# A change to a kernel

A Trainium2 kernel in raw Bass. Each change is traced through the code before it is run; then its result is given, and at the end why.

## The inputs

From the reference program:

~~~python
kernel_name = 'mk_metaformer_d2_conv_nhwc128_r2_1d9582'
~~~

The reference program's inputs, by name, type and shape:

~~~text
x: float32 [1, 128, 128, 64]
L0_conv_mask: float32 [1, 128, 128]
L0_conv_gamma: float32 [64]
L0_conv_beta: float32 [64]
L0_conv_Wq: float32 [64, 128]
L0_conv_Wk: float32 [64, 128]
L0_conv_Wv: float32 [64, 128]
L0_conv_Wb: float32 [64, 4]
L0_conv_Wu: float32 [64, 128]
L0_conv_bu: float32 [128]
L0_conv_Wo: float32 [128, 64]
L0_conv_bo: float32 [64]
L0_ffn_W: float32 [64, 64]
L0_ffn_V: float32 [64, 64]
L0_ffn_gamma: float32 [64]
L0_ffn_beta: float32 [64]
L1_conv_in_w: float32 [256, 64]
L1_conv_conv_w: float32 [128, 4]
L1_conv_conv_b: float32 [128]
L1_conv_x_w: float32 [36, 128]
L1_conv_dt_w: float32 [128, 4]
L1_conv_dt_b: float32 [128]
L1_conv_A_log: float32 [128, 16]
L1_conv_D: float32 [128]
L1_conv_out_w: float32 [64, 128]
L1_ffn_router_w: float32 [64, 8]
L1_ffn_router_b: float32 [8]
L1_ffn_expert_w: float32 [8, 64, 64]
L1_ffn_expert_b: float32 [8, 64]
~~~

## The kernel

This version passes the check below. Parts that the changes do not touch are left out, as marked.

~~~python
import numpy as np
from contextlib import ExitStack
import concourse.bass as bass
from concourse import mybir
F32 = mybir.dt.float32
BF16 = mybir.dt.bfloat16
I32 = mybir.dt.int32
ACT = mybir.ActivationFunctionType
ALU = mybir.AluOpType
AX = mybir.AxisListType
S = 128
Q = 128
D = 64
T = S * Q
GR = 4
# ... lines 16 to 20 left out
def need(eng, sem, count):
    if not (isinstance(count, int) and count <= 0):
        eng.wait_ge(sem, count)
class Chain:
    def __init__(self, eng, sem):
        self.eng, self.sem, self.n = eng, sem, 0
    def __call__(self, ins):
        self.n += 1
        ins.then_inc(self.sem, 1)
# ... lines 30 to 34 left out
class Core:
    def __init__(self, nc, ctx):
        self.nc, self.used = nc, []
        def sb(name, shape, dt=F32):
            return ctx.enter_context(nc.sbuf_tensor(name, shape, dt))
        self.x = sb("x_tok", [Q, S, D])
        self.ident = sb("ident", [128, 128])
        self.one = sb("one_col", [128, 1])
    def sem(self, name):
        self.used.append(self.nc.alloc_semaphore(name=name))
        return self.used[-1]
# ... lines 46 to 49 left out
def identity_stage(nc, c):
    with ExitStack() as ctx:
# ... lines 52 to 55 left out
        def _(pool):
            nc.gpsimd.memset(c.ident[:, :], 0.0).then_inc(blank, 1)
# ... lines 58 to 62 left out
def norm_stage(nc, c, name, var_scale, var_add, evacuate, halves=1, twice=False, load=None, more_loads=None,
               more_sets=None, before=None, use=None, keep=None):
    CR, RING = 8, 4
# ... lines 66 to 70 left out
    with ExitStack() as ctx:
        def sb(n, shape):
            return ctx.enter_context(nc.sbuf_tensor(name + n, shape, F32))
# ... lines 74 to 78 left out
        ps = ctx.enter_context(nc.psum_tensor(name + "_ps", [128, RING, GT], F32))
        sem = lambda n: c.sem(name + n)
        summed, centred, squared, spread, rooted, inverted, scaled, turned, taken, set_, more = (
            sem("_" + n) for n in ("summed", "centred", "squared", "spread", "rooted", "inverted", "scaled", "turned",
                                   "taken", "set", "more"))
        loaded = [sem("_loaded%d" % j) for j in range(RING)] if load is not None else None
# ... lines 85 to 90 left out
        def run(eng, step):
            def body(i, has):
                for j in range(RING):
                    step(i, i * RING + j, j, has(j))
            body(0, lambda j: lambda lag: lag <= j)
            body(1, lambda j: lambda lag: lag <= RING + j)
            with eng.Fori(2, NCH // RING) as i:
                body(i, lambda j: lambda lag: True)
            for d in range(LAGS):
                step(None, NCH + d, d, lambda lag: LAGS >= lag > d)
# ... lines 101 to 119 left out
        def _(dve):
            def step(i, k, j, has):
# ... lines 122 to 126 left out
                if has(2):
                    dve.wait_ge(rooted, k - 1)
                    need(dve, scaled, k - 2 - RING + 1)
                    nc.vector.reciprocal(std[:, (j - 2) % RING, :], std[:, (j - 2) % RING, :]).then_inc(inverted, 1)
# ... lines 131 to 141 left out
        def _(act):
            def step(i, k, j, has):
# ... lines 144 to 147 left out
                if has(1):
# ... lines 149 to 151 left out
                    nc.scalar.activation(std[:, b, :], squares[:, b, :], ACT.Sqrt, bias=add[:, :],
                                         scale=var_scale / D).then_inc(rooted, 1)
# ... lines 154 to 165 left out
        def _(pool):
            def step(i, k, j, has):
                if has(2):
# ... lines 169 to 175 left out
                    nc.gpsimd.tensor_tensor(out[:, b, :, 0:wide, :], src.to_broadcast(shape) if twice else src, rstd,
                                            ALU.mult).then_inc(scaled, 1)
# ... lines 178 to 181 left out
            if more_sets is not None:
                pool.wait_ge(scaled, NCH)
                pool.wait_ge(set_, (2 if wide == 1 else 1) + more_sets(set_))
        @block.tensor
        def _(pe):
            def step(i, k, j, has):
                if has(2):
                    slot = (j - 2) % RING
                    pe.wait_ge(scaled, k - 1)
                    for b in range(GPC):
                        need(pe, taken, (k - 2) * GPC + b - RING + 1)
                        bank = ps[:, ((j - 2) * GPC + b) % RING, :]
                        for r in range(GR):
                            ins = nc.tensor.transpose(bank[:, r * Q:(r + 1) * Q],
                                                      out[:, slot, b * GR + r, :, :].rearrange("q a d -> q (a d)"),
                                                      c.ident[:, :])
                        ins.then_inc(turned, 1)
# ... lines 199 to 208 left out
def attention_stage(nc, c, A, x_in):
    with ExitStack() as ctx:
        def sb(name, shape, dt=F32):
            return ctx.enter_context(nc.sbuf_tensor(name, shape, dt))
# ... lines 213 to 253 left out
        with ExitStack() as bctx:
# ... lines 255 to 268 left out
            pb = bctx.enter_context(nc.sbuf_tensor("at_pb", [Q, HEADS, S], F32))
            psb = bctx.enter_context(nc.psum_tensor("at_psb", [128, HEADS, 128], F32))
# ... lines 271 to 275 left out
            def _(pe):
# ... lines 277 to 280 left out
                for h in range(HEADS):
                    ins = nc.tensor.transpose(psb[:, h, :], pb[:, h, :], c.ident[:, :])
                ins.then_inc(turned, 1)
            @block.scalar
            def _(act):
                act.wait_ge(paired, S)
                nc.scalar.copy(pb[:, :, :], pairs[:, :, :].rearrange("v q h -> v h q")).then_inc(copied, 1)
# ... lines 288 to 313 left out
def attention_rows(nc, c, xT, xg, wq, wk, wvu, wo, bo_all, maskT, bias):
    with ExitStack() as ctx:
        def sb(name, shape, dt=F32):
            return ctx.enter_context(nc.sbuf_tensor(name, shape, dt))
# ... lines 318 to 320 left out
        gate = sb("ar_gate", [128, GR, 128])
# ... lines 322 to 330 left out
        ps_p = ctx.enter_context(nc.psum_tensor("ar_psp", [128, GT], F32))
        ps_v = ctx.enter_context(nc.psum_tensor("ar_psv", [128, 512], F32))
        ps_t = ctx.enter_context(nc.psum_tensor("ar_pst", [128, 512], F32))
# ... lines 334 to 339 left out
        sem = lambda n: c.sem("ar_" + n)
# ... lines 341 to 360 left out
        def _(pe):
            def project(g, k, which, pair):
# ... lines 363 to 376 left out
            def turn(r, j):
                pe.wait_ge(exped, r + 1)
                need(pe, e_taken, r)
                for h in range(HEADS):
                    ins = nc.tensor.transpose(ps_t[:, h * 128:(h + 1) * 128], ex[:, j % 2, h, :], c.ident[:, :])
                ins.then_inc(e_turned, 1)
            def attend(r, j):
# ... lines 384 to 387 left out
                for h in range(HEADS):
                    ins = nc.tensor.matmul(o_v[:, h, :], lhsT=exT[:, j % 2, h * 128:(h + 1) * 128],
                                           rhs=va[:, j, h, :], start=True, stop=True)
                ins.then_inc(o_made, 1)
            def turn_output(r, j):
                pe.wait_ge(scaled, r + 1)
                need(pe, o_taken, r)
                nc.tensor.transpose(o_t, og2[:, j % 2, :], c.ident[:, :]).then_inc(o_turned, 1)
# ... lines 396 to 419 left out
        def _(dve):
# ... lines 421 to 441 left out
            def normalise(r, j):
# ... lines 443 to 446 left out
                nc.vector.tensor_tensor(og2[:, b, :].rearrange("p (h c) -> p h c", h=HEADS),
                                        og[:, b, :].rearrange("p (h c) -> p h c", h=HEADS),
                                        rs[:, b, :].rearrange("p (h a) -> p h a", a=1).to_broadcast([128, HEADS, HC]),
                                        ALU.mult).then_inc(scaled, 1)
# ... lines 451 to 484 left out
        def _(act):
            def take(g, k, which):
                act.wait_ge(g_proj, 2 * g + which + 1)
                need(act, scored, GR * (g - 1))
                if which == 0:
                    for h in range(HEADS):
                        p = slice(HC * h, HC * (h + 1))
                        ins = nc.scalar.activation(qd[p, k, :, h, :], ps_p[p, :].rearrange("p (j v) -> p j v", j=GR),
                                                   ACT.Copy, scale=SCALE)
                else:
                    ins = nc.scalar.copy(kT[:, k, :], ps_p[:, :])
                ins.then_inc(g_taken, 1)
            def values(r, j):
                act.wait_ge(vu_made, r + 1)
                need(act, o_made, r - 3)
                nc.scalar.copy(va[:, j, :, 0:HC], ps_v[:, 0:128].rearrange("p (h c) -> p h c", h=HEADS)).then_inc(v_taken, 1)
                need(act, gated, r - 3)
                nc.scalar.activation(gate[:, j, :], ps_v[:, 128:256], ACT.Tanh, scale=0.5).then_inc(g_made, 1)
            def take_turned(r, j):
                act.wait_ge(e_turned, r + 1)
                need(act, o_made, r - 1)
                nc.scalar.copy(exT[:, j % 2, :], ps_t[:, :]).then_inc(e_taken, 1)
            def take_output(r, j):
                act.wait_ge(o_turned, r + 1)
                need(act, y_made, r - 1)
                nc.scalar.copy(ogT[:, j % 2, :], o_t).then_inc(o_taken, 1)
            def exponentiate(r, j):
                act.wait_ge(shifted, r + 1)
                need(act, e_turned, r - 1)
                nc.scalar.activation(ex[:, j % 2, :, :], sc[:, j, :, :], ACT.Exp).then_inc(exped, 1)
# ... lines 515 to 529 left out
def recurrence_stage(nc, c, W, V, gamma, beta):
# ... lines 531 to 534 left out
    with ExitStack() as ctx:
        def sb(name, shape, dt=F32):
            return ctx.enter_context(nc.sbuf_tensor(name, shape, dt))
# ... lines 538 to 554 left out
        with ExitStack() as bctx:
# ... lines 556 to 558 left out
            ps = bctx.enter_context(nc.psum_tensor("rn_psw", [128, 2, 512], F32))
# ... lines 560 to 589 left out
            def _(pe):
                pe.wait_ge(loaded, 128)
                nc.tensor.transpose(pt[:, 0:128], wd[:, :], c.ident[:, :])
                nc.tensor.transpose(pt[:, 128:256], vd[:, :], c.ident[:, :]).then_inc(turned, 1)
# ... lines 594 to 605 left out
                nc.tensor.transpose(pt[:, 0:128], wd[:, :], c.ident[:, :]).then_inc(turned, 1)
# ... lines 607 to 637 left out
        with ExitStack() as sctx:
# ... lines 639 to 656 left out
            def _(pe):
# ... lines 658 to 662 left out
                drive(pe, 0, 0, first=True).then_inc(summed, 1)
# ... lines 664 to 682 left out
                nc.tensor.transpose(pf[0:1, 0:128], worst[:, :], c.ident[:, :]).then_inc(worst_turned, 1)
# ... lines 684 to 743 left out
        with ExitStack() as octx:
            ring = octx.enter_context(nc.sbuf_tensor("rn_ring", [128, 2, GR, Q], F32))
            ps = octx.enter_context(nc.psum_tensor("rn_pso", [128, 2, GR, 2, D], F32))
# ... lines 747 to 750 left out
            cs = Q // L * GR
            @block.scalar
            def _(act):
                def group(g, k):
                    need(act, turned, g - 1)
                    nc.scalar.copy(ring[:, k, :, :].rearrange("p b (c j) -> p (b c) j", j=L),
# ... lines 757 to 763 left out
            def _(pe):
                def group(g, k):
                    pe.wait_ge(copied, g + 1)
                    need(pe, added, 2 * (g - 1))
                    for j in range(GR):
                        ins = nc.tensor.transpose(ps[:, k, j, :, :].rearrange("p a d -> p (a d)"),
                                                  ring[:, k, j, :], c.ident[:, :])
                    ins.then_inc(turned, 1)
# ... lines 772 to 781 left out
                        dve.wait_ge(turned, g + 1)
                        for half in range(2):
                            rows = c.x[:, bass.ds(g * GR + half * (S // 2), GR), :]
                            nc.vector.tensor_tensor(rows, rows, ps[:, k, :, half, :], ALU.add).then_inc(added, 1)
                dve.wait_ge(added, 2 * groups)
INNER, STATES, RANK, TAPS = 128, 16, 4, 4
# ... lines 788 to 801 stand in the diff
            return ctx.enter_context(nc.sbuf_tensor(name, shape, dt))
        k = dict(
            taps=sb("ss_taps", [128, 2, 2, INNER]),
            z=sb("ss_wz", [D, INNER]), bc=sb("ss_wbc", [INNER, BCW]), dt=sb("ss_wdt", [INNER, INNER]),
            out=sb("ss_wout", [INNER, D]), cb=sb("ss_cb", [INNER, 1]), db=sb("ss_db", [INNER, 1]),
            dd=sb("ss_D", [INNER, 1]), dg=sb("ss_dg", [INNER, INNER]), A=sb("ss_A", [INNER, STATES]),
            sel=sb("ss_sel", [3 * STATES, STATES], BF16))
        zero = sb("ss_zero", [D, PAD + 1])
        with ExitStack() as wctx:
            def wsb(name, shape, dt=F32):
                return wctx.enter_context(nc.sbuf_tensor(name, shape, dt))
            inx, inz = wsb("sw_inx", [INNER, D]), wsb("sw_inz", [INNER, D])
            cw, xw, dtw = wsb("sw_cw", [INNER, TAPS]), wsb("sw_xw", [RANK + BCW, INNER]), wsb("sw_dtw", [RANK, INNER])
            al, ow = wsb("sw_al", [INNER, STATES]), wsb("sw_ow", [D, INNER])
            tp = wsb("sw_tp", [INNER, 2, 2, 2, D])
            ps = wctx.enter_context(nc.psum_tensor("sw_ps", [128, 4, 512], F32))
            sem = lambda s: c.sem("sw_" + s)
            loaded, cleared, scaled, turned, copied, exped = (sem(s) for s in ("loaded", "cleared", "scaled",
# ... lines 820 to 822 left out
            def _(sp):
                n = 0
                with nc.allow_non_contiguous_dma(reason="512 weights"):
                    for dst, src in ((inx[:, :], W["in_w"][0:INNER, :]), (inz[:, :], W["in_w"][INNER:2 * INNER, :]),
# ... lines 827 to 835 left out
            def _(pool):
# ... lines 837 to 839 left out
                for part, at in enumerate((0, STATES, 2 * STATES)):
                    nc.gpsimd.affine_select(out=k["sel"][:, :], in_=k["sel"][:, :], compare_op=ALU.not_equal,
                                            fill=1.0, base=-at, pattern=[[-1, STATES]],
# ... lines 843 to 845 left out
            def _(act):
                act.wait_ge(loaded, 160)
                nc.scalar.activation(al[:, :], al[:, :], ACT.Exp).then_inc(exped, 1)
            @block.vector
            def _(dve):
                dve.wait_ge(loaded, 160)
                order = (((3, 2), (1, 0)), ((2, 3), (0, 1)))
                for way in range(2):
                    for pair in range(2):
                        for half in range(2):
                            tap = order[way][pair][half]
                            nc.vector.tensor_scalar(tp[:, way, pair, half, :], inx[:, :], cw[:, tap:tap + 1], None,
                                                    ALU.mult).then_inc(scaled, 1)
# ... lines 859 to 867 left out
                nc.vector.tensor_copy(k["bc"][:, :], ps[:, 1, 256 + RANK:256 + RANK + BCW]).then_inc(copied, 1)
                nc.vector.tensor_copy(k["dt"][:, :], ps[:, 2, 0:128]).then_inc(copied, 1)
                nc.vector.tensor_scalar(k["dg"][:, :], c.ident[:, :], k["dd"][:, :], None, ALU.mult).then_inc(copied, 1)
                dve.wait_ge(copied, 10)
            @block.tensor
            def _(pe):
                pe.wait_ge(scaled, 8)
                for way in range(2):
                    for pair in range(2):
                        nc.tensor.transpose(ps[:, 0, (2 * way + pair) * 128:(2 * way + pair + 1) * 128],
                                            tp[:, way, pair, :, :].rearrange("p a d -> p (a d)"), c.ident[:, :])
                nc.tensor.transpose(ps[0:D, 1, 0:128], inz[:, :], c.ident[:, :])
                nc.tensor.transpose(ps[:, 1, 128:128 + D], ow[:, :], c.ident[0:D, 0:D])
                nc.tensor.transpose(ps[:, 1, 256:256 + RANK + BCW], xw[:, :], c.ident[0:RANK + BCW, 0:RANK + BCW])
                nc.tensor.matmul(ps[:, 2, 0:128], lhsT=xw[0:RANK, :], rhs=dtw[:, :], start=True,
                                 stop=True).then_inc(turned, 1)
        with ExitStack() as nctx:
            SLOTS = 4
            turned_n = nctx.enter_context(nc.sbuf_tensor("ss_turned", [D, SLOTS, GT], F32))
            kept = [c.sem("ss_kept%d" % j) for j in range(SLOTS)]
            edged = c.sem("ss_edged")
            def evacuate(g, ps, slot, turn):
                need(nc.scalar, kept[slot], turn if isinstance(turn, int) and turn <= 0 else 16 * turn)
                return nc.scalar.copy(turned_n[:, slot, :], ps[0:D, :])
            def keep(sp, taken):
                with nc.allow_non_contiguous_dma(reason="the zeros beside the first and the last token"):
                    for at in (0, T + PAD + 1):
                        sp.dma_start(nd[:, at:at + PAD + 1 - (at > 0)], zero[:, 0:PAD + 1 - (at > 0)]).then_inc(edged, 16)
                for g in range(NG):
                    sp.wait_ge(taken, g + 1)
                    sp.dma_start(nd[:, PAD + 1 + g * GT:PAD + 1 + (g + 1) * GT],
                                 turned_n[:, g % SLOTS, :]).then_inc(kept[g % SLOTS], 16)
                sp.wait_ge(edged, 32)
                for j in range(SLOTS):
                    sp.wait_ge(kept[j], 16 * (NG // SLOTS))
            norm_stage(nc, c, "ss_n", 1.0, 1e-6, evacuate, keep=keep)
        for way in range(2):
            scan_direction(nc, c, nd, k, way, y_scratch, rows[way], split[way])
def scan_direction(nc, c, nd, k, way, y_scratch, rows, split):
# ... lines 907 to 913 stand in the diff
        def sem(name):
            return c.sem(N + name)
        ns = sb("n", [128, 2, TC + 2 * PAD])
        xc, dt, dtx = sb("xc", [128, 2, TC]), sb("dt", [128, 2, TC]), sb("dtx", [128, 2, TC])
        bcs = sb("bcs", [3 * STATES, 2, TC], BF16)
        brow = sb("brow", [BCW, TC])
        flat, rest = sb("flat", [128, FLAT]), sb("rest", [128, FLAT])
        parts = sb("parts", [128, 3, FLAT], BF16)
# ... lines 922 to 931 stand in the diff
        bank = lambda name: ctx.enter_context(nc.psum_tensor(N + name, [128, TC], F32))
        p_u = [bank("pu0"), bank("pu1")]
        p_y, p_p = bank("py"), bank("pp")
        b_made, v_injected, g_injected, v_decayed, g_decayed, scanned, kept, read, summed, half_summed = (
            sem(s) for s in ("b_made", "v_inj", "g_inj", "v_dec", "g_dec", "scanned", "kept", "read", "summed",
                             "half_summed"))
        (conv, conv_taken, z_made, z_copied, z_taken, dt_made, relu_made, abs_made, e_made, u_made, log_made, lost_made,
         sum_made, dt_summed, dt_done, dtx_done, bc_made, y_taken, y_joined, y_gated, projected,
         x_done, y_stored, y_loaded, zeroed) = (
            sem(s) for s in ("conv", "conv_t", "z", "z_c", "z_t", "dt", "relu", "abs", "e", "u", "log", "lost",
                             "sum", "dt_s", "dt_d", "dtx", "bc", "y_t", "y_j", "y_g",
# ... lines 943 to 952 stand in the diff
            return (n, par, s) if s < U else (n + 1, 1 - par, s - U)
# ... lines 954 to 961 stand in the diff
                    unit(n, par, s, first, last)
                    for at, step in prepare:
                        if at == s and not last:
                            step(n + 1, 1 - par)
                    for at, step in tail:
                        if at == s and not first:
                            step(n - 1, 1 - par, last)
                    for at, step in own:
                        if at == s:
                            step(n, par, last)
            for _, step in prepare:
                step(0, 0)
            chunk(0, 0, first=True)
            chunk(1, 1)
            with eng.Fori(1, NC // 2 - 1) as i:
                chunk(2 * i, 0)
                chunk(2 * i + 1, 1)
            chunk(NC - 2, 0)
            chunk(NC - 1, 1, last=True)
        @block.tensor
# ... lines 982 to 991 stand in the diff
                        ins.then_inc(z_made, 1)
                return step
# ... lines 994 to 1001 stand in the diff
                        at = PAD + off + hf.start
                        ins = nc.tensor.matmul(p_p[:, hf], lhsT=k["taps"][:, way, pair, :],
                                               rhs=ns[:, par, at:at + HALF], start=(pair == 0), stop=(pair == 1))
                    if hf.start:
                        ins.then_inc(conv, 1)
# ... lines 1007 to 1013 stand in the diff
                    if hf.start:
                        ins.then_inc(dt_made, 1)
                return step
            def in_out(hf):
                def step(m, par):
                    pe.wait_ge(conv_taken, m + 1)
                    ins = nc.tensor.matmul(p_p[0:BCW, hf], lhsT=k["bc"][:, :], rhs=xc[:, par, hf], start=True, stop=True)
# ... lines 1021 to 1026 stand in the diff
                need(pe, scanned, n * U + s - 1)
                for hf in halves:
                    ins = nc.tensor.matmul(p_u[s % 2][:, hf],
                                           lhsT=k["sel"][:, s:s + 1].to_broadcast([3 * STATES, 128]),
                                           rhs=bcs[:, par, hf], start=True, stop=True)
                ins.then_inc(b_made, 1)
            def total(n, par, s):
                if s == 0:
                    if back:
                        need(pe, y_gated, n)
                        pe.wait_ge(y_loaded, 16 * (n + 1))
                        for hf in halves:
                            ins = nc.tensor.matmul(p_y[:, hf], lhsT=c.ident[:, :], rhs=yf[:, hf], start=True, stop=False)
                        ins.then_inc(y_joined, 1)
                    else:
                        need(pe, y_taken, 2 * n)
                    for hf in halves:
                        nc.tensor.matmul(p_y[:, hf], lhsT=k["dg"][:, :], rhs=xc[:, par, hf], start=not back, stop=False)
                pe.wait_ge(read, n * U + s + 1)
                for hf in halves:
                    ins = nc.tensor.matmul(p_y[:, hf], lhsT=c.ident[:, :], rhs=hc[:, s % RING, hf],
                                           start=False, stop=(s == U - 1))
                    if s == U - 1 and not hf.start:
                        ins.then_inc(half_summed, 1)
# ... lines 1051 to 1058 stand in the diff
                    ins = nc.tensor.matmul(p_p[:, j * D:(j + 1) * D], lhsT=yo[:, j * Q:(j + 1) * Q],
                                           rhs=k["out"][:, :], start=True, stop=True)
                ins.then_inc(projected, 1)
            def unit(n, par, s, first, last):
                if first and s == 0 and s in BY_V:
                    spread_b(0, 0, 0)
# ... lines 1065 to 1079 stand in the diff
                total(NC - 1, 1, s)
            if back:
                project(NC - 1, 1, True)
        @block.scalar
        def _(act):
            def take_z(m, par, last):
                act.wait_ge(z_made, m + 1)
                need(act, y_gated, m - 1)
                nc.scalar.copy(zs[:, par, :], p_p[:, :]).then_inc(z_copied, 1)
            def silu_x(m, par):
                act.wait_ge(conv, m + 1)
                need(act, summed, U * (m - 2) + 1)
                need(act, dtx_done, m - 1)
                nc.scalar.activation(xc[:, par, :], p_p[:, :], ACT.Silu, bias=k["cb"][:, :]).then_inc(conv_taken, 1)
            def silu_z(m, par, last):
                act.wait_ge(z_copied, m + 1)
                nc.scalar.activation(zs[:, par, :], zs[:, par, :], ACT.Silu).then_inc(z_taken, 1)
            def exp_log_tables(*_):
                nc.scalar.preload_act_table_set("natural_log_exp_and_others")
            def softplus_relu(m, par):
                act.wait_ge(dt_made, m + 1)
                need(act, dt_summed, m)
                nc.scalar.activation(tc[:, :], p_p[:, :], ACT.Relu, bias=k["db"][:, :]).then_inc(relu_made, 1)
            def softplus_abs(m, par):
                need(act, lost_made, m)
                nc.scalar.activation(ta[:, :], p_p[:, :], ACT.Abs, bias=k["db"][:, :]).then_inc(abs_made, 1)
            def softplus_exp(m, par):
                act.wait_ge(abs_made, m + 1)
                act.wait_ge(relu_made, m + 1)
                nc.scalar.activation(p_p[:, :], ta[:, :], ACT.Exp, scale=-1.0).then_inc(e_made, 1)
            def softplus_one(m, par):
                act.wait_ge(e_made, m + 1)
                nc.scalar.activation(ta[:, :], p_p[:, :], ACT.Identity, bias=c.one[:, :]).then_inc(u_made, 1)
            def softplus_log(m, par):
                act.wait_ge(u_made, m + 1)
                need(act, sum_made, m)
# ... lines 1116 to 1122 stand in the diff
                act.wait_ge(bc_made, m + 1)
                need(act, r_stored, 16 * m)
# ... lines 1125 to 1130 stand in the diff
                src = rows[bass.ds(m, 1), 0:STATES, :].rearrange("a r (b t) -> (a r b) t", t=FLAT)
                nc.scalar.dma_start(flat[:, :], src).then_inc(f_loaded, 16)
            def part_high(m, par):
                act.wait_ge(f_loaded, 16 * (m + 1))
                need(act, p_stored, 16 * m)
                nc.scalar.copy(parts[:, 0, :], flat[:, :]).then_inc(high, 1)
            def part_middle(m, par):
                act.wait_ge(remained, m + 1)
                nc.scalar.copy(parts[:, 1, :], rest[:, :]).then_inc(middle, 1)
            def store_parts(m, par):
                act.wait_ge(lowest, m + 1)
                dst = split[bass.ds(m, 1), :, :, :].rearrange("a k s (b t) -> (a s b) k t", t=FLAT)
                nc.scalar.dma_start(dst, parts[:, :, :]).then_inc(p_stored, 16)
            def load_parts(m, par):
                act.wait_ge(p_stored, 16 * (m + 1))
                need(act, b_made, NV * (m - 1))
# ... lines 1147 to 1165 stand in the diff
                nc.scalar.copy(yo[:, halves[0]], p_y[:, halves[0]]).then_inc(y_taken, 1)
                act.wait_ge(summed, U * (m + 1))
# ... lines 1168 to 1193 stand in the diff
                take_y(NC - 1, 1, True)
        @block.gpsimd
        def _(pool):
            def linear_and_log(m, par):
                pool.wait_ge(relu_made, m + 1)
                pool.wait_ge(log_made, m + 1)
# ... lines 1200 to 1204 left out
                nc.gpsimd.tensor_tensor(rest[:, :], flat[:, :], parts[:, 0, :], ALU.subtract).then_inc(remained, 1)
            def part_low(m, par):
                pool.wait_ge(middle, m + 1)
                pool.wait_ge(remained, m + 1)
                nc.gpsimd.tensor_tensor(parts[:, 2, :], rest[:, :], parts[:, 1, :], ALU.subtract).then_inc(lowest, 1)
            def inject(n, par, s):
# ... lines 1211 to 1219 stand in the diff
                pool.wait_ge(scanned, n * U + s + 1)
                need(pool, summed, n * U + s + 1 - RING)
                nc.gpsimd.tensor_tensor(hc[:, s % RING, :], h[:, s % RING, :], cc[:, s % C_RING, :],
                                        ALU.mult).then_inc(read, 1)
            def unit(n, par, s, first, last):
                if first and s == 0:
                    for j in range(INJECT_AHEAD):
                        if j in BY_G:
                            inject(0, 0, j)
                m, mpar, ms = after(n, par, s + INJECT_AHEAD)
                if ms in BY_G and not (last and s + INJECT_AHEAD >= U):
                    inject(m, mpar, ms)
                if s:
                    read_c(n, s - 1)
                elif not first:
                    read_c(n - 1, U - 1)
            nc.gpsimd.memset(state[:, :], 0.0).then_inc(zeroed, 1)
            run(pool, unit, [(7, part_rest), (9, linear_and_log), (10, part_low)])
            read_c(NC - 1, U - 1)
        @block.vector
        def _(dve):
            def lost(m, par):
                dve.wait_ge(u_made, m + 1)
                dve.wait_ge(e_made, m + 1)
                nc.vector.scalar_tensor_tensor(out=p_p[:, :], in0=ta[:, :], scalar=1.0, in1=p_p[:, :],
                                               op0=ALU.subtract, op1=ALU.subtract).then_inc(lost_made, 1)
            def step_sum(m, par):
                dve.wait_ge(sum_made, m + 1)
                dve.wait_ge(lost_made, m + 1)
                nc.vector.tensor_tensor(p_p[:, :], tc[:, :], p_p[:, :], ALU.subtract).then_inc(dt_summed, 1)
            def dt_x(m, par):
                dve.wait_ge(dt_done, m + 1)
                need(dve, v_injected, NV * (m - 1))
                need(dve, g_injected, NG_ * (m - 1))
                nc.vector.tensor_tensor(dtx[:, par, :], p_p[:, :], xc[:, par, :], ALU.mult).then_inc(dtx_done, 1)
            def gate(m, par, last):
                need(dve, projected, m)
                dve.wait_ge(z_taken, m + 1)
                dve.wait_ge(summed, U * (m + 1))
                nc.vector.tensor_tensor(yo[:, :], p_y[:, :], zs[:, par, :], ALU.mult).then_inc(y_gated, 1)
            def add_x(m, par, last):
                dve.wait_ge(projected, m + 1)
                rows = TC // Q
                xr = c.x[:, bass.ds(m * -rows + (NC - 1) * rows, rows), :]
                nc.vector.tensor_tensor(xr, xr, p_p[:, 0:rows * D].rearrange("p (r d) -> p r d", d=D),
                                        ALU.add).then_inc(x_done, 1)
            def inject(n, par, s):
                if s == BY_V[0]:
                    dve.wait_ge(dtx_done, n + 1)
                dve.wait_ge(b_made, n * NV + BY_V.index(s) + 1)
                nc.vector.tensor_tensor(p_u[s % 2][:, :], p_u[s % 2][:, :], dtx[:, par, :],
                                        ALU.mult).then_inc(v_injected, 1)
            def unit(n, par, s, first, last):
                if first and s == 0 and s in BY_V:
# ... lines 1274 to 1285 stand in the diff
                    dve.wait_ge(g_injected, n * NG_ + r + 1)
                    dve.wait_ge(g_decayed, n * NG_ + r + 1)
                    decays, inputs = p_u[s % 2][:, :], dbx[:, r % B_RING, :]
                nc.vector.tensor_tensor_scan(out=flow(h[:, s % RING, :]), data0=flow(decays), data1=flow(inputs),
                                             initial=state[:, s:s + 1], op0=ALU.mult, op1=ALU.add).then_inc(scanned, 1)
                m, mpar, ms = after(n, par, s + 1)
                if ms in BY_V and not (last and s == U - 1):
# ... lines 1293 to 1299 stand in the diff
        @block.sync
        def _(sp):
            def load_n(m):
                if m >= 2:
                    sp.wait_ge(conv, m - 1)
                    if back:
                        sp.wait_ge(z_made, m - 1)
                W_ = TC + 2 * PAD
# ... lines 1308 to 1310 left out
            def spread_row(dst, m, row, spread):
                src = rows[m, row, :].rearrange("(a t) -> a t", a=1).to_broadcast([128, TC])
                sp.dma_start(dst, src).then_inc(spread, 16)
            def spread_c(n, s):
                if s == 0:
                    sp.wait_ge(r_stored, 16 * (n + 1))
                need(sp, read, n * U + s + 1 - C_RING)
                spread_row(cc[:, s % C_RING, :], n, STATES + s, c_spread[s % C_RING])
            def spread_b(n, s):
# ... lines 1320 to 1327 stand in the diff
            def load_y(n):
                need(sp, y_joined, n)
                sp.dma_start(yf[:, :], y_scratch[:, base(n):base(n) + TC]).then_inc(y_loaded, 16)
            def chunk(n, first=False, last=False):
                for s in range(U):
                    if s == 8 and not first and not back:
                        store_y(n - 1)
                    if s == 10 and back and not last:
                        load_y(n + 1)
                    m, _, ms = after(n, 0, s + 4)
                    if ms in BY_G and m < NC:
                        spread_b(m, ms)
                    spread_c(n, s)
                    if s == 11 and n + 2 < NC:
# ... lines 1342 to 1344 left out
            if back:
                load_y(0)
            for s in range(4):
                if s in BY_G:
                    spread_b(0, s)
            chunk(0, first=True)
            for n in range(1, NC - 1):
                chunk(n)
            chunk(NC - 1, last=True)
            if not back:
                store_y(NC - 1)
                sp.wait_ge(y_stored, 16 * NC)
EXPERTS = 8
def experts_stage(nc, c, W, out):
    SLOTS = 4
    with ExitStack() as ctx:
        def sb(name, shape, dt=F32):
            return ctx.enter_context(nc.sbuf_tensor(name, shape, dt))
# ... lines 1363 to 1365 left out
        wt = sb("ex_wt", [Q, S, EXPERTS])
# ... lines 1367 to 1374 left out
        routes = rctx.enter_context(nc.psum_tensor("er_ps", [Q, S, EXPERTS], F32))
# ... lines 1376 to 1410 left out
        def rsb(name, shape):
            return rctx.enter_context(nc.sbuf_tensor(name, shape, F32))
# ... lines 1413 to 1417 left out
        sem = lambda n: c.sem("er_" + n)
# ... lines 1419 to 1435 left out
        def _(act):
            act.wait_ge(shifted, 1)
            nc.scalar.activation(e[:, :, :], p[:, :, :], ACT.Exp).then_inc(exped, 1)
# ... lines 1439 to 1466 left out
        with ExitStack() as ectx:
            hw = ectx.enter_context(nc.sbuf_tensor("ee_hw", [Q, GR, 1 + EXPERTS, D], F32))
            ps = ectx.enter_context(nc.psum_tensor("ee_ps", [Q, GR, EXPERTS, D], F32))
# ... lines 1470 to 1492 left out
            def _(act):
                def carry(g):
                    for j in range(GR):
                        r = g * GR + j
                        need(act, summed, r - GR + 1)
                        nc.scalar.copy(hw[:, j, 0:1, :], c.x[:, bass.ds(r, 1), :]).then_inc(carried, 1)
# ... lines 1499 to 1580 left out
~~~

## The check

Each version is built for the chip and then run in the instruction-level simulator with its race detector on. The run must end, and the outputs must be finite and agree with the reference within bounds. A version can fail by a data race, a semaphore race, a deadlock, NaN or inf, wrong values, a read of memory that it has not written, or a refusal by the build. The simulator fills memory that was never written with NaN and refuses most reads of bytes that still belong to an earlier tile.

## Change 1, to the kernel above

~~~diff
--- before.py
+++ after.py
@@ -788,14 +788,17 @@
 TC = 1024
 HALF = TC // 2
 RING = 4
-C_RING, B_RING, DECAY_RING = 4, 3, 5
-DECAY_AHEAD, INJECT_AHEAD, LAG_SUM = 3, 2, 4
-BY_G = (2, 5, 7, 10, 13, 15)
-BY_V = tuple(s for s in range(16) if s not in BY_G)
+C_RING, B_RING, DECAY_RING, TURN_RING = 4, 3, 5, 2
+DECAY_AHEAD, INJECT_AHEAD, SCALE_AHEAD, LAG_SUM = 3, 2, 3, 4
+BY_V = (1, 5, 8, 14)
+BY_A = (2, 3, 4, 7, 9, 10, 12, 13, 15)
+BY_D = tuple(sorted(BY_V + BY_A))
+BY_G = tuple(s for s in range(STATES) if s not in BY_D)
 NC = T // TC
 PAD = 4
 BCW = 2 * STATES
 FLAT = STATES * TC // 128
+BLOCKS = TC // Q
 def state_space_stage(nc, c, W, y_scratch, rows, nd, split):
     with ExitStack() as ctx:
         def sb(name, shape, dt=F32):
@@ -907,7 +910,8 @@
     back = way == 1
     N = "sb_" if back else "sf_"
     U = STATES
-    NV, NG_ = len(BY_V), len(BY_G)
+    NV, NG_, NA, ND = len(BY_V), len(BY_G), len(BY_A), len(BY_D)
+    PAIRS = U // 2
     with ExitStack() as ctx:
         def sb(name, shape, dt=F32):
             return ctx.enter_context(nc.sbuf_tensor(N + name, shape, dt))
@@ -922,10 +926,12 @@
         h, hc = sb("h", [128, RING, TC]), sb("hc", [128, RING, TC])
         cc = sb("cc", [128, C_RING, TC])
         dA = sb("dA", [128, DECAY_RING, TC])
-        bb, dbx = sb("bb", [128, B_RING, TC]), sb("dbx", [128, B_RING, TC])
+        bb, dbx = sb("bb", [128, TC]), sb("dbx", [128, B_RING, TC])
         ta, tb, tc = (sb(s, [128, TC]) for s in ("ta", "tb", "tc"))
         state = sb("state", [128, STATES])
         yo = sb("yo", [128, TC])
+        bT, dtxT = sb("bT", [128, 2, BLOCKS, STATES]), sb("dtxT", [128, BLOCKS, INNER])
+        sT = sb("sT", [128, TURN_RING, BLOCKS, INNER])
         if back:
             zs = sb("zs", [128, 2, TC])
             yf = sb("yf", [128, TC])
@@ -943,10 +949,12 @@
                              "proj", "x_d", "y_st", "y_ld", "zero"))
         r_copied, r_stored, f_loaded, high, remained, middle, lowest, p_stored = (
             sem(s) for s in ("r_copied", "r_stored", "f_loaded", "high", "remained", "middle", "lowest", "p_stored"))
+        bt_made, bt_taken, x_turned, xt_taken, scaled, turned_in = (
+            sem(s) for s in ("bt_made", "bt_taken", "x_turned", "xt_taken", "scaled", "turned_in"))
         p_loaded = [sem("p_loaded%d" % j) for j in range(2)]
         n_loaded = [sem("n_loaded%d" % j) for j in range(2)]
         c_spread = [sem("c_spread%d" % j) for j in range(C_RING)]
-        b_spread = [sem("b_spread%d" % j) for j in range(B_RING)]
+        b_spread = sem("b_spread")
         block = ctx.enter_context(nc.Block())
         halves = [slice(0, HALF), slice(HALF, TC)]
         def after(n, par, s):
@@ -954,8 +962,10 @@
         def base(n):
             return n * -TC + (NC - 1) * TC if back else n * TC
         def past(order, n, s, ring):
-            r = order.index(s) - ring
-            return n * U + order[r] + 1 if r >= 0 else (n - 1) * U + order[r + len(order)] + 1
+            r = order.index(s)
+            if r >= ring:
+                return n * U + order[r - ring] + 1
+            return (n - 1) * U + order[max(q for q in range(len(order)) if q % ring == r % ring)] + 1
         def run(eng, unit, prepare=(), tail=(), own=()):
             def chunk(n, par, first=False, last=False):
                 for s in range(U):
@@ -982,10 +992,9 @@
         def _(pe):
             def gate_in(hf):
                 def step(m, par, last):
-                    pe.wait_ge(r_copied, NC if last else m + 2)
+                    pe.wait_ge(bt_taken, NC if last else m + 2)
                     if last:
-                        pe.wait_ge(dt_done, NC)
-                        pe.wait_ge(dtx_done, NC)
+                        pe.wait_ge(xt_taken, NC)
                     ins = nc.tensor.matmul(p_p[:, hf], lhsT=k["z"][:, :],
                                            rhs=ns[0:D, par, PAD + hf.start:PAD + hf.stop], start=True, stop=True)
                     if hf.start:
@@ -994,8 +1003,7 @@
             def convolve(hf):
                 def step(m, par):
                     pe.wait_ge(n_loaded[par], 16 * (m + 2 - par))
-                    need(pe, dt_done, m)
-                    need(pe, dtx_done, m)
+                    need(pe, xt_taken, m)
                     if back:
                         need(pe, x_done, m - 2)
                     for pair, off in enumerate((1, 3) if back else (0, -2)):
@@ -1007,7 +1015,7 @@
                 return step
             def step_size(hf):
                 def step(m, par):
-                    pe.wait_ge(r_copied, m + 1)
+                    pe.wait_ge(bt_taken, m + 1)
                     if back:
                         need(pe, z_copied, m)
                     ins = nc.tensor.matmul(p_p[:, hf], lhsT=k["dt"][:, :], rhs=xc[:, par, hf], start=True, stop=True)
@@ -1021,6 +1029,24 @@
                     if hf.start:
                         ins.then_inc(bc_made, 1)
                 return step
+            def columns_b(m, par):
+                pe.wait_ge(r_copied, m + 1)
+                for j in range(BLOCKS):
+                    ins = nc.tensor.matmul(p_p[:, j * STATES:(j + 1) * STATES], lhsT=xc[:, par, j * Q:(j + 1) * Q],
+                                           rhs=k["bc"][:, 0:STATES], start=True, stop=True)
+                ins.then_inc(bt_made, 1)
+            def turn_x(m, par):
+                pe.wait_ge(dtx_done, m + 1)
+                for j in range(BLOCKS):
+                    ins = nc.tensor.transpose(p_p[:, j * Q:(j + 1) * Q], dtx[:, par, j * Q:(j + 1) * Q], c.ident[:, :])
+                ins.then_inc(x_turned, 1)
+            def turn_in(n, s):
+                r = BY_A.index(s)
+                pe.wait_ge(scaled, n * NA + r + 1)
+                need(pe, scanned, n * U + s - 1)
+                for j in range(BLOCKS):
+                    ins = nc.tensor.transpose(p_u[s % 2][:, j * Q:(j + 1) * Q], sT[:, r % TURN_RING, j, :], c.ident[:, :])
+                ins.then_inc(turned_in, 1)
             def spread_b(n, par, s):
                 if s == BY_V[0]:
                     pe.wait_ge(p_loaded[par], 8 * (n + 2 - par))
@@ -1051,8 +1077,7 @@
                 ins.then_inc(summed, 1)
             def project(m, par, last):
                 pe.wait_ge(y_gated, m + 1)
-                pe.wait_ge(dt_done, NC if last else m + 3)
-                pe.wait_ge(dtx_done, NC if last else m + 3)
+                pe.wait_ge(xt_taken, NC if last else m + 3)
                 pe.wait_ge(z_copied, NC if last else m + 2)
                 need(pe, x_done, m)
                 for j in range(TC // Q):
@@ -1065,15 +1090,17 @@
                 m, mpar, ms = after(n, par, s + 1)
                 if ms in BY_V and not (last and s == U - 1):
                     spread_b(m, mpar, ms)
+                if ms in BY_A and not (last and s == U - 1):
+                    turn_in(m, ms)
                 if s >= LAG_SUM:
                     total(n, par, s - LAG_SUM)
                 elif not first:
                     total(n - 1, 1 - par, s - LAG_SUM + U)
             a, b = halves
             prepare = [(0, convolve(a)), (0, convolve(b)), (2, in_out(a)), (3, in_out(b)),
-                       (5, step_size(a)), (6, step_size(b))]
+                       (4, columns_b), (6, step_size(a)), (6, step_size(b)), (13, turn_x)]
             if back:
-                run(pe, unit, prepare, [(13, project)], [(4, gate_in(a)), (4, gate_in(b))])
+                run(pe, unit, prepare, [(14, project)], [(5, gate_in(a)), (5, gate_in(b))])
             else:
                 run(pe, unit, prepare)
             for s in range(U - LAG_SUM, U):
@@ -1116,7 +1143,7 @@
                 nc.scalar.activation(tb[:, :], ta[:, :], ACT.Ln).then_inc(log_made, 1)
             def take_dt(m, par):
                 act.wait_ge(dt_summed, m + 1)
-                need(act, v_decayed, NV * (m - 1))
+                need(act, v_decayed, ND * (m - 1))
                 need(act, g_decayed, NG_ * (m - 1))
                 nc.scalar.copy(dt[:, par, :], p_p[:, :]).then_inc(dt_done, 1)
             def bc_rows(m, par):
@@ -1125,6 +1152,23 @@
                 nc.scalar.copy(brow[:, :], p_p[0:BCW, :]).then_inc(r_copied, 1)
                 act.wait_ge(r_copied, m + 1)
                 nc.scalar.dma_start(rows[bass.ds(m, 1), :, :].rearrange("a r t -> (a r) t"), brow[:, :]).then_inc(r_stored, 16)
+            def take_columns_b(m, par):
+                act.wait_ge(bt_made, m + 1)
+                nc.scalar.copy(bT[:, par, :, :].rearrange("p j s -> p (j s)"), p_p[:, 0:BLOCKS * STATES]).then_inc(bt_taken, 1)
+            def take_turned_x(m, par):
+                act.wait_ge(x_turned, m + 1)
+                need(act, scaled, NA * m)
+                nc.scalar.copy(dtxT[:, :, :].rearrange("p j d -> p (j d)"), p_p[:, :]).then_inc(xt_taken, 1)
+            def scale(n, par, s):
+                r = BY_A.index(s)
+                if r == 0:
+                    act.wait_ge(bt_taken, n + 1)
+                    act.wait_ge(xt_taken, n + 1)
+                need(act, turned_in, n * NA + r + 1 - TURN_RING)
+                for j in range(BLOCKS):
+                    ins = nc.scalar.activation(sT[:, r % TURN_RING, j, :], dtxT[:, j, :], ACT.Copy,
+                                               scale=bT[:, par, j, s:s + 1])
+                ins.then_inc(scaled, 1)
             def load_flat(m, par):
                 act.wait_ge(r_stored, 16 * (m + 1))
                 need(act, remained, m)
@@ -1147,19 +1191,19 @@
                 src = split[bass.ds(m, 1), :, :, :].rearrange("a k s t -> (a k s) t")
                 nc.scalar.dma_start(bcs[:, par, :], src).then_inc(p_loaded[par], 16)
             def decay_v(n, par, s):
-                if s == BY_V[0]:
+                if s == BY_D[0]:
                     act.wait_ge(dt_done, n + 1)
-                need(act, scanned, past(BY_V, n, s, DECAY_RING))
-                nc.scalar.activation(dA[:, BY_V.index(s) % DECAY_RING, :], dt[:, par, :], ACT.Exp,
+                need(act, scanned, past(BY_D, n, s, DECAY_RING))
+                nc.scalar.activation(dA[:, BY_D.index(s) % DECAY_RING, :], dt[:, par, :], ACT.Exp,
                                      scale=k["A"][:, s:s + 1]).then_inc(v_decayed, 1)
             def decay_g(n, par, s):
                 need(act, scanned, n * U + s - 1)
                 nc.scalar.activation(p_u[s % 2][:, :], dt[:, par, :], ACT.Exp,
                                      scale=k["A"][:, s:s + 1]).then_inc(g_decayed, 1)
             def keep(n, s):
-                act.wait_ge(scanned, n * U + s + 1)
+                act.wait_ge(scanned, n * U + s + 2)
                 e = 0 if back else TC - 1
-                nc.scalar.copy(state[:, s:s + 1], h[:, s % RING, e:e + 1]).then_inc(kept, 1)
+                nc.scalar.copy(state[:, s:s + 2], h[:, s % RING:s % RING + 2, e]).then_inc(kept, 1)
             def take_y(m, par, last):
                 need(act, y_stored, 16 * m)
                 act.wait_ge(half_summed, m + 1)
@@ -1168,26 +1212,34 @@
                 nc.scalar.copy(yo[:, halves[1]], p_y[:, halves[1]]).then_inc(y_taken, 1)
             def unit(n, par, s, first, last):
                 if first and s == 0:
+                    if s in BY_G:
+                        decay_g(0, 0, s)
                     for j in range(DECAY_AHEAD):
-                        if j in BY_V:
+                        if j in BY_D:
                             decay_v(0, 0, j)
+                    for j in range(SCALE_AHEAD):
+                        if j in BY_A:
+                            scale(0, 0, j)
                 m, mpar, ms = after(n, par, s + 1)
                 if ms in BY_G and not (last and s == U - 1):
                     decay_g(m, mpar, ms)
                 m, mpar, ms = after(n, par, s + DECAY_AHEAD)
-                if ms in BY_V and not (last and s + DECAY_AHEAD >= U):
+                if ms in BY_D and not (last and s + DECAY_AHEAD >= U):
                     decay_v(m, mpar, ms)
-                if s >= 2:
-                    keep(n, s - 2)
-                elif not first:
-                    keep(n - 1, s - 2 + U)
+                m, mpar, ms = after(n, par, s + SCALE_AHEAD)
+                if ms in BY_A and not (last and s + SCALE_AHEAD >= U):
+                    scale(m, mpar, ms)
+                if s % 2 and s >= 3:
+                    keep(n, s - 3)
+                elif s % 2 and not first:
+                    keep(n - 1, s - 3 + U)
             act.wait_ge(zeroed, 1)
-            prepare = [(1, silu_x), (4, bc_rows), (5, load_flat), (6, part_high), (7, softplus_relu), (7, softplus_abs),
-                       (8, softplus_exp), (8, softplus_one), (8, softplus_log), (9, part_middle), (11, store_parts),
-                       (11, take_dt), (12, load_parts)]
+            prepare = [(1, silu_x), (4, bc_rows), (5, load_flat), (5, take_columns_b), (6, part_high), (7, softplus_relu),
+                       (7, softplus_abs), (8, softplus_exp), (8, softplus_one), (8, softplus_log), (9, part_middle),
+                       (11, take_dt), (12, store_parts), (14, take_turned_x), (14, load_parts)]
             exp_log_tables()
             if back:
-                run(act, unit, prepare, [(1, silu_z)], [(1, exp_log_tables), (5, take_z)])
+                run(act, unit, prepare, [(1, silu_z)], [(1, exp_log_tables), (6, take_z)])
                 silu_z(NC - 1, 1, True)
             else:
                 run(act, unit, prepare[:1] + [(1, exp_log_tables)] + prepare[1:], [(LAG_SUM - 1, take_y)])
@@ -1211,9 +1263,9 @@
                 r = BY_G.index(s)
                 if r == 0:
                     pool.wait_ge(dtx_done, n + 1)
-                pool.wait_ge(b_spread[r % B_RING], 16 * (n * (NG_ // B_RING) + r // B_RING + 1))
+                pool.wait_ge(b_spread, 16 * (n * NG_ + r + 1))
                 need(pool, scanned, past(BY_G, n, s, B_RING))
-                nc.gpsimd.tensor_tensor(dbx[:, r % B_RING, :], dtx[:, par, :], bb[:, r % B_RING, :],
+                nc.gpsimd.tensor_tensor(dbx[:, r % B_RING, :], dtx[:, par, :], bb[:, :],
                                         ALU.mult).then_inc(g_injected, 1)
             def read_c(n, s):
                 pool.wait_ge(c_spread[s % C_RING], 16 * (n * (U // C_RING) + s // C_RING + 1))
@@ -1274,12 +1326,16 @@
                     inject(0, 0, 0)
                 u = n * U + s
                 flow = lambda t: t[:, ::-1] if back else t[:, :]
-                need(dve, kept, u + 1 - RING)
+                if s % 2 == 0:
+                    need(dve, kept, n * PAIRS + (s - RING) // 2 + 1)
                 need(dve, read, u + 1 - RING)
-                if s in BY_V:
-                    r = BY_V.index(s)
-                    dve.wait_ge(v_decayed, n * NV + r + 1)
-                    dve.wait_ge(v_injected, n * NV + r + 1)
+                if s in BY_D:
+                    r = BY_D.index(s)
+                    dve.wait_ge(v_decayed, n * ND + r + 1)
+                    if s in BY_A:
+                        dve.wait_ge(turned_in, n * NA + BY_A.index(s) + 1)
+                    else:
+                        dve.wait_ge(v_injected, n * NV + BY_V.index(s) + 1)
                     decays, inputs = dA[:, r % DECAY_RING, :], p_u[s % 2][:, :]
                 else:
                     r = BY_G.index(s)
@@ -1293,7 +1349,7 @@
                     inject(m, mpar, ms)
             dve.wait_ge(zeroed, 1)
             run(dve, unit, [(9, lost), (10, step_sum), (12, dt_x)],
-                [(LAG_SUM - 1, gate), (14, add_x)] if back else [])
+                [(LAG_SUM - 1, gate), (15, add_x)] if back else [])
             if back:
                 gate(NC - 1, 1, True)
                 add_x(NC - 1, 1, True)
@@ -1320,8 +1376,8 @@
                 r = BY_G.index(s)
                 if r == 0:
                     sp.wait_ge(r_stored, 16 * (n + 1))
-                need(sp, g_injected, n * NG_ + r + 1 - B_RING)
-                spread_row(bb[:, r % B_RING, :], n, s, b_spread[r % B_RING])
+                need(sp, g_injected, n * NG_ + r)
+                spread_row(bb[:, :], n, s, b_spread)
             def store_y(n):
                 sp.wait_ge(y_taken, 2 * n + 2)
                 sp.dma_start(y_scratch[:, base(n):base(n) + TC], yo[:, :]).then_inc(y_stored, 16)
~~~

### Trace

Step 1. Hunks in order.
- Constants: `BY_V=(1,5,8,14)`, `BY_A=(2,3,4,7,9,10,12,13,15)`, `BY_D` their 13 members, `BY_G=(0,6,11)`, `TURN_RING=2`, `SCALE_AHEAD=3`, `BLOCKS=8`.
- Sizes: NV=4, NG_=3, NA=9, ND=13, PAIRS=8.
- Buffers: `bb` is single; `bT`, `dtxT` and `sT` are new.
- Semaphores: six new ones and one `b_spread`.
- `past` is rewritten for rings that do not divide the order.
- PE: `columns_b`, `turn_x`, `turn_in`; waits move to `bt_taken` and `xt_taken`.
- ACT: `take_columns_b`, `take_turned_x`, `scale`; paired `keep`; decay by BY_D; step order.
- Pool, DVE and SP: counts of `b_spread`, `kept`, `turned_in` and `g_injected`.

Step 2. Space. Growth is 1024 (`bT`) + 4096 (`dtxT`) + 8192 (`sT`) − 8192 (`bb`) = 5120 bytes. For the backward direction:
- x, ident and one: 33284; weights and zero about 4096; `ns` 8256.
- xc/dt/dtx 24576; bcs and brow 8192; flat/rest/parts 1792.
- h/hc 32768; cc 16384; dA 20480; bb/dbx 16384.
- ta/tb/tc 12288; state 64; yo 4096; new buffers 13312; zs/yf 12288.

The sum is about 208260, against about 208 KiB (the Trainium skill's SBUF page gives about 208 KiB usable). About 4.7 KiB remains on the printed lines. PSUM stays at four tensors of two banks.

Step 3. `past` and the decay ring. BY_D=(1,2,3,4,5,7,8,9,10,12,13,14,15), ring 5. For r=0 the largest q with q%5=0 is 10, so s=13 and the wait is scanned ≥ 16(n-1)+14. For r=1, q=11 gives s=14; r=2 gives s=15; r=3, q=8, gives s=10; r=4, q=9, gives s=12. The slot is r%5 on both sides, so each wait names the true last user although 13 is no multiple of 5. Pool: `BY_G` has 3 entries and ring 3, so r=0 maps to q=0, correct.

Step 4. Operands and layout. `columns_b` gives [tokens,16] per block in `p_p[:, 0:128]`, one bank. `scale` multiplies `dtxT[:, j, :]` by `bT[:, par, j, s:s+1]`, a [128,1] pointer, giving tokens × inner; `turn_in` transposes each block into 128 columns of `p_u[s % 2]`, none crossing a bank. That equals dtx times B. All writes are fp32, on engines that reach PSUM.

Step 5. Is `p_p` still handed over correctly? The chain is convolve, silu_x, in_out (conv_taken), bc_rows, columns_b (`r_copied, m + 1`), take_columns_b, step_size (`bt_taken, m + 1`), softplus, take_dt, dt_x, turn_x (`dtx_done, m + 1`), take_turned_x, and next convolve (`xt_taken, m`). Backward, gate_in runs as an own step at 5, so m=n and `bt_taken, m + 2` is the count after chunk n+1's columns; step_size then waits z_copied. Project at 14 waits `xt_taken, m + 3` with m=n-1, meaning n+2, after turn_x. Each reader has its handover.

Step 6. Paired keep. ACT at s=3 runs keep(n,0), waits scanned 16n+2, and reads slots 0:2; s=15 runs keep(12); s=1 runs keep(n-1,14). DVE at s=0 waits kept 8n-1, covering pair (12,13), slots 0 and 1; s=2 waits 8n, covering (14,15). State columns 0 and 1 of chunk n were kept at 8(n-1)+1, which is lower. At n=0 the counts are -1 and 0, skipped. Pairs hold.

Step 7. `bb` and `b_spread`. SP waits `g_injected` 3n+r before rewriting `bb`; the pool waits 16(3n+r+1). Only one DMA is outstanding, so no later increment can stand in for an earlier one. At s=2 SP waits 1, supplied by pool inject(0) at its start; no cycle.

Step 8. `dtxT` has one buffer. take_turned_x(m) waits `scaled, NA * m`; at unit 14 of chunk n this is 9(n+1), and the ninth scale (s=15) was issued at unit 12. Ordered and reachable. `bT[par]`: bt_made(m) comes from PE after its turn_in(m-2, 15), which waited on those scales. `dtx[par]`: dt_x(m) follows dt_done(m+1), which ACT issues after take_turned_x(m-2), hence after that turn.

Step 9. Does `sT` respect its ring across a chunk boundary? `scale` uses slot `r % TURN_RING` and waits `turned_in, n * NA + r + 1 - TURN_RING`. Inside chunk 0: r=2 (s=4) waits 1, so r=0 of slot 0 was read; r=8 (s=15) waits 7, so r=6 of slot 0 was read. Both right.

At the boundary NA=9 is odd. Chunk 0's r=8 sits in slot 8%2=0. Chunk 1's r=0 (s=2) also takes slot 0, and waits 9+0+1-2 = 8. Eight means r=7 (s=13) was read, slot 1. The reader of slot 0, turn_in(0,15), is the ninth increment. The wait is one short.

Step 10. Does another wait close it? ACT issues scale(1, par 1, 2) in unit 15 of chunk 0. Before it:
- decay_g(1,0) waits scanned 15, scan of s=14.
- decay_v(1,2), r=1, waits scanned 15 as well.
- scale's `bt_taken` ≥ 2 and `xt_taken` ≥ 2; the latter follows x_turned 2, from turn_x at PE unit 13.

turn_in(0,15) is issued at PE unit 14, after turn_x, and waits only scaled 9 and scanned 14. Scan 14 takes `v_injected`, from spread_b(14) at PE unit 13, also before it. Besides the later scale(1, 3), only scan 15 consumes turned_in 9, and nothing on ACT waits for scan 15 until decay_v(1,3) in unit 0 of chunk 1, after the write. keep(12) in unit 15 comes after scale and asks for scan 13. Load_parts waits p_stored and b_made of older work. So the ACT write of `sT[:, 0]` and the eight PE transposes reading `sT[:, 0]` are unordered. For chunk 1 to 2 the same holds: wait 17, reader is 18. Chunk 1's r=1 waits 9, correct for slot 1.

Step 11. Remaining deadlock check. scale(13) at unit 10 waits turn_in(10), PE unit 9, which needs scan 8; decay_v(8) was issued at unit 5. take_turned_x at unit 14 needs dt_x at DVE 12, which needs take_dt at ACT 11. store_parts at 12 needs part_low at pool 10. The prologue runs in the same order with zero counts skipped. No cycle appears.

Step 12. Weighing. Layout, `p_p` handovers, decay ring, kept pairs and `bb` hold. The one fault is the two-slot `sT` ring reused with a plain count over nine uses per chunk: the first scale of chunk 1 may overwrite the block being transposed for s=15 of chunk 0. Nothing orders the accesses on any schedule, so the forecast is a data race on `sT`, first in the forward direction at the boundary of chunks 0 and 1. Wrong values would only follow if timing let the write land before those reads were done.

Verdict before the run: it fails with a data race (chance of passing: 7 in 100).

### Result

The version failed with a data race.

~~~text
RaceCondition: Single-core race (core 0)
WRITE(sf_sT) without proper synchronization with prior op READ(sf_sT) which is PE instruction #2387, but this WRITE is only synchronized with PE instructions through #2386.
Prior Instruction I-5593 :  PE Matmult wait:S[sf_scanned]>=14 out=[dt.float32@sf_pu1_set:[[1024, 128], [1, 128]]] in=[dt.float32@ident_set:[[128, 128], [1, 128]], dt.float32@sf_sT_set:[[2048, 128], [1, 128]]] start_tensor_calc=True stop_tensor_calc=True is_transpose=True tile_size=(128, 128) tile_position=(0, 0) 
Current Instruction I-6875 : ACT Activation wait:S[sf_turned_in]>=8 out=[dt.float32@sf_sT_set:[[2048, 128], [1, 128]]] in=[dt.float32@sf_dtxT_set:[[1024, 128], [1, 128]], 0, dt.float32@sf_bT_set+130:[[256, 128], [1, 1]], 0] func=ActivationFunctionType.Copy 
~~~

## Trying a fix

Step 9 found it. `sf_sT_set` at offset 0 is slot 0; the PE read waiting `sf_scanned` 14 is turn_in(0, 15). The ACT write reads `bT` at 130, so chunk 1, s=2, and waits `sf_turned_in` 8, not 9. Slots must alternate across chunks.

~~~diff
--- before.py
+++ after.py
@@ -1041,10 +1041,11 @@
                     ins = nc.tensor.transpose(p_p[:, j * Q:(j + 1) * Q], dtx[:, par, j * Q:(j + 1) * Q], c.ident[:, :])
                 ins.then_inc(x_turned, 1)
-            def turn_in(n, s):
+            def turn_in(n, par, s):
                 r = BY_A.index(s)
                 pe.wait_ge(scaled, n * NA + r + 1)
                 need(pe, scanned, n * U + s - 1)
                 for j in range(BLOCKS):
-                    ins = nc.tensor.transpose(p_u[s % 2][:, j * Q:(j + 1) * Q], sT[:, r % TURN_RING, j, :], c.ident[:, :])
+                    ins = nc.tensor.transpose(p_u[s % 2][:, j * Q:(j + 1) * Q],
+                                              sT[:, (par * NA + r) % TURN_RING, j, :], c.ident[:, :])
                 ins.then_inc(turned_in, 1)
             def spread_b(n, par, s):
@@ -1092,5 +1093,5 @@
                     spread_b(m, mpar, ms)
                 if ms in BY_A and not (last and s == U - 1):
-                    turn_in(m, ms)
+                    turn_in(m, mpar, ms)
                 if s >= LAG_SUM:
                     total(n, par, s - LAG_SUM)
@@ -1167,5 +1168,5 @@
                 need(act, turned_in, n * NA + r + 1 - TURN_RING)
                 for j in range(BLOCKS):
-                    ins = nc.scalar.activation(sT[:, r % TURN_RING, j, :], dtxT[:, j, :], ACT.Copy,
+                    ins = nc.scalar.activation(sT[:, (par * NA + r) % TURN_RING, j, :], dtxT[:, j, :], ACT.Copy,
                                                scale=bT[:, par, j, s:s + 1])
                 ins.then_inc(scaled, 1)
~~~

With two slots and `par` the parity of n, `(par * NA + r) % TURN_RING` equals the parity of the running use 9n+r, also inside the `Fori` loop. A wait for 9n+r-1 then names the slot's last reader: chunk 1's first scale takes slot 1 after count 8, its second slot 0 after 9. No wait or byte is added. What remains is a hidden race elsewhere, most likely in the backward order on `p_p`; a recount of its handovers finds none. Chance of passing: 86 in 100.

The patched version passed the check.

The run confirms that alternating the slots by chunk parity cures the fault, in both directions, under the simulator; the patched version was not run on a chip. Alternating is not the only mend, although the try says that slots must alternate: with the old slots, a wait for 9n at the first scale of chunk n would also name the last reader of slot 0. With the patch two turned blocks may still be in flight and no part of the change is given up. The pass found no second fault on `p_p`. The printed rings show no other place to mend.

## Why change 1 failed

The wait in `scale` counts back `TURN_RING` running uses. Such a count names the slot's last reader if the slot is picked by the same running use, or if the uses per chunk are a multiple of the ring. Otherwise the count must be worked out from the slot's real last user, as `past` does for the 13 uses of the five-slot `dA` ring, or another wait must order the two accesses. Before the change the rings met this: `BY_G` had 6 members for 3 slots and `BY_V` 10 for 5.

A chip is exposed too: the Trainium skill's overview page says engines run independently and unsynchronised access to one memory is a real hazard, so PE could transpose overwritten data (not run).

The trace in hindsight. The forecast was right. Step 9 found the fault, and step 10 decided it by showing that the other ACT waits stop before `turn_in` for s=15. The run of change 1 confirms the pair, the slot, the chunk boundary and the direction.

Step 2, "About 4.7 KiB remains": about 212,800 less 208260 is about 4,500 bytes, which is about 4.5 KiB. The space sum rests on the printed allocations. The pass of the patched version, under the same allocations, settles the doubt on space, and those on deadlock and the other handovers for the simulator only.

To carry over. When a ring is indexed by a position that restarts each chunk but guarded by a running count, check that the uses per chunk are a multiple of the ring size. If not, compare the wait with the slot's real last reader at the first chunk boundary, for each slot. The ring is still safe if that wait, or another one before the write, reaches the last reader.
